# A change to a kernel

A Trainium2 kernel in raw Bass. Each change is traced through the code before it is run; then its result is given, and at the end why.

## The inputs

From the reference program:

~~~python
kernel_name = 'mk_vit_tower_cls_d1_tok_img768_r4_8ad60f'
~~~

The reference program's inputs, by name, type and shape:

~~~text
x: float32 [64, 3, 224, 224]
cls_tok: float32 [1, 1, 192]
L0_tok_W: float32 [192, 768]
L0_tok_b: float32 [192]
L0_attn_W_in: float32 [192, 768]
L0_attn_conv_w: float32 [4, 384, 384]
L0_attn_conv_b: float32 [384]
L0_attn_W_x: float32 [384, 32]
L0_attn_W_dt: float32 [384, 384]
L0_attn_b_dt: float32 [384]
L0_attn_A_log: float32 [384, 16]
L0_attn_D: float32 [384]
L0_attn_W_out: float32 [384, 192]
L0_attn_gamma: float32 [192]
L0_attn_beta: float32 [192]
L0_ffn_switch_w: float32 [192, 8]
L0_ffn_switch_b: float32 [8]
L0_ffn_w1: float32 [8, 192, 768]
L0_ffn_b1: float32 [8, 768]
L0_ffn_w2: float32 [8, 768, 192]
L0_ffn_b2: float32 [8, 192]
~~~

## The kernel

This version passes the check below. Parts that the changes do not touch are left out, as marked.

~~~python
from contextlib import ExitStack
import concourse.bass as bass
from concourse import mybir
F32 = mybir.dt.float32
I32 = mybir.dt.int32
BF16 = mybir.dt.bfloat16
U32 = mybir.dt.uint32
ALU = mybir.AluOpType
ACT = mybir.ActivationFunctionType
AX = mybir.AxisListType
ds = bass.ds
P = 128
IMAGES = 64
PAIRS = IMAGES // 2
PATCHES = 196
L = PATCHES + 1
TOK = IMAGES * L
N2 = 2 * L
H0 = 99
HSTEP = L - H0
DIM = 192
DLO = DIM - P
PD = 768
KP = PD // P
INNER = 384
MB = INNER // P
NS = 16
# ... lines 28 to 33 left out
COLS = 2 * IMAGES
# ... lines 35 to 44 left out
FOLDED = range(6)
SUMS = NS - len(FOLDED)
C_ON_POOL = (0, 2, 4, 6, 8, 10)
C_ON_DVE = tuple(s for s in range(NS) if s not in C_ON_POOL)
PIECES = (0, 2, 3)
POOL_SET = 8 + 2 * GRING
def need(eng, sem, count):
    if not isinstance(count, int) or count > 0:
        eng.wait_ge(sem, count)
def sums_until(s):
    return s + 1 - sum(1 for k in FOLDED if 2 * k <= s)
def build(nc, x, cls_tok, tok_w, tok_b, w_inx, w_zlo, w_zhi, conv_w, conv_b, w_x, w_dt, b_dt, a_log, d_skip, w_out, gamma,
# ... lines 57 to 60 left out
    with ExitStack() as ctx:
        def sb(name, shape, dt=F32):
            return ctx.enter_context(nc.sbuf_tensor(name, shape, dt))
        def sem(name):
            return ctx.enter_context(nc.semaphore(name))
        ident = sb("ident", [P, P])
        wtok = sb("wtok", [P, KP, DIM])
        v_lo = sb("v_lo", [P, TAPS, INNER])
        v_hi = sb("v_hi", [P, 2, INNER])
        wz_lo = sb("wz_lo", [P, INNER])
        wz_hi = sb("wz_hi", [DLO, INNER])
        wx = sb("wx", [P, MB, 4, 2 * NS])
        pick = sb("pick", [P, 2 * NS, P], BF16)
        wdt = sb("wdt", [P, MB, INNER])
        wout = sb("wout", [P, MB, DIM])
# ... lines 76 to 81 stand in the diff
        bet = sb("bet", [H0, DIM])
        sww_lo = sb("sww_lo", [P, E])
        sww_hi = sb("sww_hi", [DLO, E])
# ... lines 85 to 91 stand in the diff
            for k in shape:
                n *= k
            v = arena[0:parts, at[0]:at[0] + n]
            at[0] += n + n % 2
            if len(shape) == 2:
                v = v.rearrange("p (a b) -> p a b", a=shape[0])
            elif len(shape) == 3:
                v = v.rearrange("p (a b c) -> p a b c", a=shape[0], b=shape[1])
            elif len(shape) == 4:
                v = v.rearrange("p (a b c d) -> p a b c d", a=shape[0], b=shape[1], c=shape[2])
            return v
        patches = carve(P, KP, 2, L)
# ... lines 104 to 108 left out
        xz = [carve(P, 2 * MB, N2) for _ in range(2)]
        spv = carve(P, MB, N2)
        spe = carve(P, MB, N2)
        spl = carve(P, MB, N2)
        spt = carve(P, MB, N2)
        delta = [carve(P, MB, N2) for _ in range(2)]
        du = [carve(P, MB, N2) for _ in range(2)]
        bcf = carve(P, N2)
        c_copy = [carve(P, N2) for _ in C_ON_POOL]
        bc3 = [carve(P, L).bitcast(BF16) for _ in range(2)]
        y = carve(P, MB, N2)
        decay = [carve(P, MB, 2, L) for _ in range(A_BUFS)]
        hb_at = at[0]
        hb = [carve(P, MB, N2) for _ in range(B_BUFS)]
        rows = [carve(H0, 4, 2 * DIM) for _ in range(2)]
        h2_lo = carve(P, 4, H0)
        h2_hi = carve(DLO, 4, H0)
# ... lines 126 to 129 left out
        raw_taps = arena[:, hb_at:hb_at + TAPS * MB * INNER].rearrange("p (t k n) -> p t k n", t=TAPS, k=MB)
        raw_win = y.rearrange("p a b -> p (a b)")[:, 0:MB * DIM].rearrange("p (k n) -> p k n", k=MB)
        a_end = at[0]
        at[0] = 0
# ... lines 134 to 151 left out
        before = carve(H0, H0)
# ... lines 153 to 171 left out
        wp = [carve(P, FF + KF * DIM + KF) for _ in range(2)]
        w1h = [carve(DLO, FF) for _ in range(2)]
        b2r = [carve(P, DIM) for _ in range(2)]
        g_lo = [carve(P, TS) for _ in range(2)]
        g_hi = [carve(DLO, TS) for _ in range(2)]
# ... lines 177 to 183 stand in the diff
        ps_k = pb[5:7]
        ps_t = pb[7]
        ps_g = pb[3:5]
        s_const = sem("consts_landed")
        s_taps = sem("raw_taps_landed")
# ... lines 189 to 196 left out
        s_tokmm = sem("tok_product_done")
        s_hres = sem("residual_copied")
        s_h = sem("h_ready")
# ... lines 200 to 207 left out
        s_gev = sem("front_product_copied")
        s_x = sem("x_ready")
        s_z = sem("z_ready")
        s_bcrest = sem("bc_rest_ready")
        s_bcmid = sem("bc_second_part_ready")
        s_bc3 = sem("bc_parts_ready")
        s_bb = sem("b_spread")
        s_cb = sem("c_spread")
        s_spa = sem("softplus_abs")
        s_spe = sem("softplus_exp")
# ... lines 218 to 224 stand in the diff
        s_bx = sem("bx_ready")
        s_scan = sem("scan_done")
        s_mul = sem("hc_ready")
        s_mulp = sem("hc_by_gpsimd_ready")
        s_cc = sem("c_copied")
# ... lines 230 to 232 left out
        s_ysum = sem("state_sum_done")
        s_yev = sem("y_ready")
        s_ysz = sem("y_gated")
        s_opmm = sem("out_product_done")
# ... lines 237 to 283 left out
        BC, DT, Z = MB, MB + 1, 2 * MB + 1
        def bank(t):
            return ps_k[t - Z] if Z <= t < Z + 2 else ps_t
        def o_tile(c):
            return ps_k[c // 2][0:H0, (c % 2) * DIM:(c % 2 + 1) * DIM]
# ... lines 289 to 300 left out
        def _(sp):
            for dst, src in (
                (wtok[:, :, :], tok_w), (wz_lo[:, :], w_zlo), (wz_hi[:, :], w_zhi), (wdt[:, :, :], w_dt),
                (wout[:, :, :], w_out), (cb[:, :], conv_b), (bdt[:, :], b_dt), (dsk[:, :], d_skip), (neg_a[:, :, :], a_log),
                (tok_bias[:, 0, :], tok_b.partition_broadcast(H0)), (tok_bias[:, 1, :], tok_b.partition_broadcast(H0)),
# ... lines 306 to 308 left out
            ):
                sp.dma_start(dst, src).then_inc(s_const, 16)
# ... lines 311 to 313 left out
            sp.dma_start(tok_bias[0:1, 0, :], cls_tok).then_inc(s_clsrow, 16)
            def load_patches(n):
                need(sp, s_tokmm, 2 * n)
                sp.dma_start(patches[:, :, :, 1:L], x[ds(n, 1)].rearrange("o p k b n -> (o p) k b n")
                             if not isinstance(n, int) else x[n]).then_inc(s_patch, 16)
            def store_rows(n, r):
                sp.wait_ge(s_rows, n + 1)
                t = rows_dram[ds(n * N2, N2), :].rearrange("(b t) d -> t b d", b=2)
# ... lines 322 to 334 left out
            with sp.Fori(4, PAIRS - 3, 2) as i:
                body(i, 0, True)
                body(i + 1, 1, True)
            body(PAIRS - 2, 0, False)
            body(PAIRS - 1, 1, False)
            store_rows(PAIRS - 1, 1)
# ... lines 341 to 365 left out
            for r in range(2):
                sp.wait_ge(s_stored[r], 16 * PAIRS)
# ... lines 368 to 370 left out
        def _(pool):
            pool.memset(ident[:, :], 0.0).then_inc(s_pool0, 1)
            pool.memset(minus_half[:, :], -0.5).then_inc(s_pool0, 1)
            pool.wait_ge(s_pool0, 2)
            pool.affine_select(out=ident[:, :], in_=ident[:, :], compare_op=ALU.not_equal, fill=1.0, base=0,
                               pattern=[[-1, P]], channel_multiplier=1).then_inc(s_pool0, 1)
            def rstd(n, which):
                s_in, mv, rs, nb, s_out = ((s_ve1, mv1, rs1, nb1, s_rs1), (s_ve2, mv2, rs2, nb2, s_rs2),
                                           (s_ve3, mv3, rs3, nb3, s_rs3))[which - 1]
                pool.wait_ge(s_in, n + 1)
                pool.tensor_tensor(rs[:, :], mv[:, :, 1], minus_half[0:H0, :], ALU.pow).then_inc(s_pow[which - 1], 1)
                pool.wait_ge(s_pow[which - 1], n + 1)
                pool.tensor_tensor(nb[:, :], mv[:, :, 0], rs[:, :], ALU.mult).then_inc(s_out, 1)
            def times_c(n, s):
                x = C_ON_POOL.index(s)
                pool.wait_ge(s_scan, NS * n + s + 1)
                pool.wait_ge(s_cc, len(C_ON_POOL) * n + x + 1)
# ... lines 388 to 393 stand in the diff
                a, b = hb[2 * k % B_BUFS], hb[(2 * k + 1) % B_BUFS]
                pool.tensor_tensor(b[:, :, :], a[:, :, :], b[:, :, :], ALU.add).then_inc(s_fold, 1)
            def apply_gamma(n, r):
                pool.wait_ge(s_onorm, n + 1)
                v = rows[r][:, :, 0:DIM]
                pool.tensor_tensor(v, v, gam[:, :].unsqueeze(1).to_broadcast([H0, 4, DIM]), ALU.mult).then_inc(s_gam, 1)
            def gate_y(n, r):
                pool.wait_ge(s_yev, MB * (n + 1))
                pool.wait_ge(s_z, n + 1)
                pool.tensor_tensor(y[:, :, :], y[:, :, :], xz[r][:, MB:2 * MB, :], ALU.mult).then_inc(s_ysz, 1)
            def add_beta(n):
                pool.wait_ge(s_hres, n + 1)
                pool.tensor_tensor(hres[:, :, :], hres[:, :, :], bet[:, :].unsqueeze(1).to_broadcast([H0, 4, DIM]),
                                   ALU.add).then_inc(s_hbeta, 1)
            def add_residual(n, r):
                pool.wait_ge(s_gam, n + 1)
# ... lines 410 to 417 stand in the diff
                pool.tensor_tensor(du[r][:, :, :], delta[r][:, :, :], xz[r][:, 0:MB, :], ALU.mult).then_inc(s_du, 1)
            def body(i, r, front, tokens):
                back = not isinstance(i, int) or i >= 1
                o = 1 - r
                for j in range(NS):
                    if back:
# ... lines 424 to 426 left out
                            add_beta(i - 1)
                        if j == 5:
                            rstd(i - 1, 2)
                        if j == 6:
                            apply_gamma(i - 1, o)
# ... lines 432 to 452 stand in the diff
                body(i, 0, True, True)
                body(i + 1, 1, True, True)
            body(PAIRS - 2, 0, True, False)
            body(PAIRS - 1, 1, False, False)
            n = PAIRS - 1
            gate_y(n, 1)
            add_beta(n)
            rstd(n, 2)
            apply_gamma(n, 1)
            add_residual(n, 1)
            rstd(n, 3)
            pool.wait_ge(s_stored[0], 16 * PAIRS)
            pool.wait_ge(s_stored[1], 16 * PAIRS)
            pool.wait_ge(s_lg, PAIRS)
# ... lines 467 to 531 left out
        def _(act):
# ... lines 533 to 535 left out
            act.activation(neg_a[:, :, :], neg_a[:, :, :], ACT.Copy, scale=-1.0).then_inc(s_nega, 1)
            def decays(n, r, s):
                b = s % A_BUFS
                if s == 0:
                    act.wait_ge(s_delta, n + 1)
                need(act, s_scan, NS * n + s - A_BUFS + 1)
                for m in range(MB):
# ... lines 543 to 548 stand in the diff
                act.activation(hres[:, :, :], h[r][:, :, :], ACT.Copy).then_inc(s_hres, 1)
            def normalise(n, dst, src, rs, nb, s_rs, s_out):
                act.wait_ge(s_rs, n + 1)
                for c in range(4):
                    ins = act.activation(dst(c), src(c), ACT.Identity, scale=rs[:, c:c + 1], bias=nb[:, c:c + 1])
                ins.then_inc(s_out, 1)
# ... lines 555 to 563 left out
            def copy_front_t(n, b):
# ... lines 565 to 567 left out
                act.activation(t_lo[:, b, 1:L + 1], ps_k[b][:, 0:L], ACT.Copy)
                act.activation(t_hi[0:DLO, b, 1:L + 1], ps_k[b][0:DLO, L:2 * L], ACT.Copy)
                act.activation(t_hi[DLO:P, b, 0:L], ps_k[b][0:DLO, L:2 * L], ACT.Copy).then_inc(s_trf_copied, 1)
            def copy_c(n, s):
                x = C_ON_POOL.index(s)
                act.wait_ge(s_cb, NS * n + s + 1)
                need(act, s_mulp, len(C_ON_POOL) * (n - 1) + x + 1)
                act.activation(c_copy[x], ps_c[:, 0:N2], ACT.Copy).then_inc(s_cc, 1)
            def copy_product(n, r, t):
                act.wait_ge(s_gmm, 10 * n + t + 1)
                src = bank(t)[:, 0:N2]
                if t < BC:
                    if t == 0:
                        need(act, s_yev, MB * (n - 1))
                        need(act, s_du, n - 1)
                    ins = act.activation(xz[r][:, t, :], src, ACT.Identity, bias=cb[:, t:t + 1])
                elif t == BC:
                    need(act, s_cb, NS * (n - 1))
                    need(act, s_bc3, n)
                    act.activation(bcf, src, ACT.Copy)
                    ins = act.activation(bc3[r], src, ACT.Copy)
                elif t < Z:
# ... lines 590 to 596 stand in the diff
                        need(act, s_ysz, n - 1)
                    ins = act.activation(xz[r][:, MB + t - Z, :], src, ACT.Copy)
                ins.then_inc(s_gev, 1)
            def silu_x(n, r):
                act.wait_ge(s_gev, 10 * n + BC)
                act.activation(xz[r][:, 0:MB, :], xz[r][:, 0:MB, :], ACT.Silu).then_inc(s_x, 1)
            def silu_z(n, r):
                act.wait_ge(s_gev, 10 * (n + 1))
                act.activation(xz[r][:, MB:2 * MB, :], xz[r][:, MB:2 * MB, :], ACT.Silu).then_inc(s_z, 1)
            def softplus(n):
                act.wait_ge(s_gev, 10 * n + Z)
                act.activation(spe[:, :, :], spe[:, :, :], ACT.Exp, scale=-1.0).then_inc(s_spe, 1)
                act.wait_ge(s_spe, n + 1)
                act.activation(spl[:, :, :], spe[:, :, :], ACT.Ln, bias=1.0).then_inc(s_spl, 1)
            def copy_back_t(n, b):
# ... lines 612 to 614 left out
                act.activation(h2_lo[:, 2 * b:2 * b + 2, :], ps_t[:, 0:2 * H0], ACT.Copy)
                act.activation(h2_hi[:, 2 * b:2 * b + 2, :], ps_t[0:DLO, 2 * H0:4 * H0], ACT.Copy).then_inc(s_trb_copied, 1)
            def body(i, r, front, tokens):
                back = not isinstance(i, int) or i >= 1
                o = 1 - r
                n = i + 1
                for j in range(NS):
                    if j == 0:
                        copy_product(i, r, Z + 2)
                        if front:
                            copy_front_t(n, 0)
                            copy_front_t(n, 1)
                    if front:
                        for t in {2: (0,), 5: (1,), 7: (2,), 9: (BC,), 10: (DT,), 11: (DT + 1,), 12: (DT + 2,),
                                  14: (Z,), 15: (Z + 1,)}.get(j, ()):
                            copy_product(n, o, t)
                        if j == 7:
# ... lines 632 to 641 stand in the diff
                        row_norm(i - 1, o)
                    if back and j == 13:
                        copy_back_t(i - 1, 0)
                    if back and j == 13:
                        copy_back_t(i - 1, 1)
                    if j in C_ON_POOL:
                        copy_c(i, j)
                    if j + LEAD < NS:
                        decays(i, r, j + LEAD)
                    elif front:
                        decays(n, o, j + LEAD - NS)
# ... lines 653 to 661 stand in the diff
                copy_product(0, 0, t)
            softplus(0)
            front_norm(1, 1)
            for s in range(LEAD):
                decays(0, 0, s)
            for i in range(4):
                body(i, i % 2, True, True)
            with act.Fori(4, PAIRS - 3, 2) as i:
                body(i, 0, True, True)
# ... lines 671 to 676 stand in the diff
            copy_back_t(PAIRS - 1, 1)
            act.wait_ge(s_exin, 1)
            act.activation(ex, ex, ACT.Exp).then_inc(s_exout, 1)
            def tile_copies(k, r):
                act.wait_ge(s_mtr, k + 1)
                need(act, s_m1, KF * (k - 1))
                act.activation(g_lo[r], ps_t[:, 0:TS], ACT.Copy)
                act.activation(g_hi[r], ps_t[0:DLO, TS:2 * TS], ACT.Copy).then_inc(s_mtc, 1)
            def gelus(k, r):
                b1 = wp[r][:, FF + KF * DIM:]
                need(act, s_m2, 2 * (k - 1))
                for f in range(KF):
                    act.wait_ge(s_m1, KF * k + f + 1)
                    act.activation(hid[r][:, f, :], (ps_y + ps_g[0:1])[f % 4][:, 0:TS], ACT.Gelu,
                                   bias=b1[:, f:f + 1]).then_inc(s_hid, 1)
# ... lines 692 to 702 left out
        def _(pe):
            pe.wait_ge(s_taps, 32)
            n = 0
            for k in range(TAPS):
                for lo, m in ((0, P), (P, DLO)):
# ... lines 708 to 714 left out
            def tok(n, b, first, last):
                if first == 0:
                    if b == 0:
                        pe.wait_ge(s_patch, 16 * (n + 1))
                    need(pe, s_trf_copied, 2 * n)
# ... lines 720 to 727 stand in the diff
                if b == 0:
                    pe.wait_ge(s_hn, n + 1)
                need(pe, s_gev, 10 * (n - 1) + Z + 1 + b)
                for f in (1, 0):
                    c = f * HSTEP
                    pe.transpose(ps_k[b][:, c:c + H0], hn[:, 2 * b + f, 0:P], ident[0:H0, 0:H0])
                    mm = pe.transpose(ps_k[b][0:DLO, L + c:L + c + H0], hn[:, 2 * b + f, P:DIM], ident[0:H0, 0:H0])
                mm.then_inc(s_trf, 1)
            def product(n, r, t, first=0, last=6):
                o = bank(t)
                if first == 0:
                    if t == 0:
                        pe.wait_ge(s_trf_copied, 2 * (n + 1))
                    if t == BC:
                        pe.wait_ge(s_x, n + 1)
                    if t in (Z, Z + 1):
                        need(pe, s_h, min(n + 2, PAIRS) if isinstance(n, int) else n + 2)
                    elif t == Z + 2:
                        need(pe, s_lg, n - 1)
                        pe.wait_ge(s_gev, 10 * n + Z)
                    else:
                        need(pe, s_gev, 10 * n + t)
                if t < BC:
                    c = slice(t * P, (t + 1) * P)
                    for k in range(first, last):
                        if k < TAPS:
                            mm = pe.matmul(o[:, 0:N2], v_lo[:, k, c], t_lo[:, :, k:k + L], start=(k == 0), stop=False)
                        else:
                            k2 = k - TAPS
                            mm = pe.matmul(o[:, 0:N2], v_hi[:, k2, c], t_hi[:, :, 2 * k2:2 * k2 + L], start=False,
                                           stop=(k2 == 1))
                elif t == BC:
                    for k in range(MB):
                        mm = pe.matmul(o[:, 0:N2], wx[:, k].rearrange("p c n -> p (c n)"), xz[r][:, k, :], start=(k == 0),
                                       stop=(k == MB - 1))
                elif t < Z:
                    for k in range(MB):
                        mm = pe.matmul(o[:, 0:N2], wdt[:, k, (t - DT) * P:(t - DT + 1) * P], xz[r][:, k, :],
                                       start=(k == 0), stop=(k == MB - 1))
                else:
                    c = slice((t - Z) * P, (t - Z + 1) * P)
                    pe.matmul(o[:, 0:N2], wz_lo[:, c], t_lo[:, :, 1:L + 1], start=True, stop=False)
                    mm = pe.matmul(o[:, 0:N2], wz_hi[:, c], t_hi[0:DLO, :, 1:L + 1], start=False, stop=True)
                if last == 6:
                    mm.then_inc(s_gmm, 1)
            def spread_b(n, r, s):
                if s == 0:
                    pe.wait_ge(s_bc3, n + 1)
                need(pe, s_bx, NS * n + s)
                pe.matmul(ps_b[:, 0:N2], pick[:, s, :], bc3[r], start=True, stop=True).then_inc(s_bb, 1)
            def spread_c(n, r, s):
                c_used(pe, n if s else n - 1, (s - 1) % NS)
                pe.matmul(ps_c[:, 0:N2], pick[:, NS + s, :], bc3[r], start=True, stop=True).then_inc(s_cb, 1)
            def state_sum(n, s):
                if sums_until(s) == 1:
                    need(pe, s_yev, MB * n)
                if s // 2 in FOLDED:
                    pe.wait_ge(s_fold, len(FOLDED) * n + s // 2 + 1)
                else:
                    c_applied(pe, n, s)
                for m in range(MB):
# ... lines 789 to 794 stand in the diff
                    if isinstance(n, int) and n >= PAIRS - 2:
                        pe.wait_ge(s_gev, 10 * PAIRS)
                        pe.wait_ge(s_onorm, n)
                    else:
                        pe.wait_ge(s_trf_copied, 2 * (n + 3))
                for f in range(2):
                    c = b * L + f * HSTEP
                    for k in range(MB):
                        mm = pe.matmul(ps_k[b][0:H0, f * DIM:(f + 1) * DIM], y[:, k, c:c + H0], wout[:, k, :],
                                       start=(k == 0), stop=(k == MB - 1))
                mm.then_inc(s_opmm, 1)
            def back_t(n, r, b):
                if b == 0:
                    pe.wait_ge(s_rows, n + 1)
                    pe.wait_ge(s_gev, min(10 * (n + 2) + Z, 10 * PAIRS) if isinstance(n, int) else 10 * (n + 2) + Z)
                need(pe, s_trb_copied, 2 * n + b)
                for f in range(2):
                    src = rows[r][:, 2 * b + f, DIM:2 * DIM]
                    pe.transpose(ps_t[:, f * H0:(f + 1) * H0], src[:, 0:P], ident[0:H0, 0:H0])
                    mm = pe.transpose(ps_t[0:DLO, (2 + f) * H0:(3 + f) * H0], src[:, P:DIM], ident[0:H0, 0:H0])
# ... lines 815 to 822 left out
            def body(i, r, front, tokens):
                back = not isinstance(i, int) or i >= 1
                o = 1 - r
                n = i + 1
                for j in range(NS):
                    if back and j == 2:
                        out_product(i - 1, 0)
                    if back and j == 3:
                        out_product(i - 1, 1)
                    if back and j == 14:
                        router(i - 1)
                    if front:
                        for args in {0: ((0, 0, 3),), 1: ((0, 3, 6),), 2: ((1, 0, 1),), 3: ((1, 1, 2),), 4: ((1, 2, 6),),
                                     5: ((2, 0, 3),), 6: ((2, 3, 6),), 8: ((BC,),), 9: ((DT,),), 10: ((DT + 1,),),
                                     11: ((DT + 2,),), 13: ((Z,),), 14: ((Z + 1,),), 15: ((Z + 2,),)}.get(j, ()):
                            product(n, o, *args)
                    if tokens:
# ... lines 840 to 842 left out
                    if back and j == 12:
                        back_t(i - 1, o, 0)
                    if back and j == 13:
                        back_t(i - 1, o, 1)
                    if tokens and j == 15:
                        front_t(i + 2, 0)
                        front_t(i + 2, 1)
                    if j + 2 < NS:
                        spread_b(i, r, j + 2)
                    elif front:
                        spread_b(n, o, j + 2 - NS)
                    if j + 1 < NS:
                        spread_c(i, r, j + 1)
                    elif front:
                        spread_c(n, o, 0)
                    if j >= 2 and j % 2 == 0 and j // 2 - 1 in FOLDED:
# ... lines 859 to 864 stand in the diff
            pe.wait_ge(s_vcopy, VPROD + 2)
            tok(0, 0, 0, 2 * KP)
            tok(0, 1, 0, 2 * KP)
            front_t(0, 0)
            front_t(0, 1)
            tok(1, 0, 0, 2 * KP)
            tok(1, 1, 0, 2 * KP)
# ... lines 872 to 880 left out
            with pe.Fori(4, PAIRS - 3, 2) as i:
                body(i, 0, True, True)
                body(i + 1, 1, True, True)
            body(PAIRS - 2, 0, True, False)
            body(PAIRS - 1, 1, False, False)
            n = PAIRS - 1
# ... lines 887 to 891 left out
            def rank(src):
                for half in range(2):
                    v = src.rearrange("p e c -> p (e c)")[:, half * 512:(half + 1) * 512]
                    pe.matmul(ps_k[half][0:H0, :], before, v, start=True, stop=True)
                    mm = pe.matmul(ps_g[half][0:H0, :], every, v, start=True, stop=True)
                mm.then_inc(s_ranked, 1)
            pe.wait_ge(s_pool0, 3 + POOL_SET + 2)
            pe.wait_ge(s_lg, PAIRS)
            pe.wait_ge(s_ohr, 1)
            rank(oh)
            with pe.Fori(0, BISECT, 1) as t:
                pe.wait_ge(s_cnt, t + 1)
                pe.matmul(ps_y[0][0:H0, 0:E], every, cnt, start=True, stop=True).then_inc(s_bis, 1)
            pe.wait_ge(s_cnt, BISECT + 1)
            pe.matmul(ps_y[0][0:H0, 0:E], every, cnt, start=True, stop=True).then_inc(s_bis, 1)
            pe.wait_ge(s_tie, 1)
            rank(sel)
            def tile_t(k, g):
                pe.wait_ge(s_gat[g], 64 * ((k - g) // GRING + 1) if isinstance(k, int) else 64 // GRING * (k - g) + 64)
                need(pe, s_mtc, k)
                for f in range(2):
                    pe.transpose(ps_t[:, f * P:(f + 1) * P], grow[g][:, f, DIM:DIM + P], ident[:, :])
                    mm = pe.transpose(ps_t[0:DLO, TS + f * P:TS + (f + 1) * P], grow[g][:, f, DIM + P:2 * DIM], ident[:, :])
                mm.then_inc(s_mtr, 1)
            def hidden(k, r):
                pe.wait_ge(s_w[r], 48 * ((k - r) // 2 + 1) if isinstance(k, int) else 24 * (k - r) + 48)
                pe.wait_ge(s_mtc, k + 1)
                for f in range(KF):
                    o = (ps_y + ps_g[0:1])[f % 4][:, 0:TS]
                    need(pe, s_hid, KF * k + f - 3)
                    c = slice(f * P, (f + 1) * P)
                    pe.matmul(o, wp[r][:, c], g_lo[r], start=True, stop=False)
                    pe.matmul(o, w1h[r][:, c], g_hi[r], start=False, stop=True).then_inc(s_m1, 1)
            def expert_out(k, r):
                w2 = wp[r][:, FF:FF + KF * DIM].rearrange("p (f d) -> p f d", f=KF)
                need(pe, s_mbias, k)
                for f in range(2):
                    for c in range(KF):
                        if f == 0:
                            pe.wait_ge(s_hid, KF * k + c + 1)
                        mm = pe.matmul(ps_k[f][:, 0:DIM], hid[r][:, c, f * P:(f + 1) * P], w2[:, c, :], start=(c == 0),
# ... lines 933 to 947 left out
        def _(dve):
# ... lines 949 to 951 left out
            for b in range(A_BUFS):
                ins = dve.memset(decay[b][:, :, :, 0:1], 0.0)
            ins.then_inc(s_dve0, 1)
            n = 0
            for k in range(TAPS):
# ... lines 957 to 960 left out
                o = v_hi[0:DLO, k // 2, :] if k % 2 == 0 else v_hi[DLO:P, k // 2, :]
                dve.tensor_copy(o, ps_g[n % 2][0:DLO, 0:INNER]).then_inc(s_vcopy, 1)
                n += 1
            dve.wait_ge(s_const, 16 * CONSTS)
            dve.wait_ge(s_clsrow, 16)
            dve.memset(rows[0][:, :, :], 0.0).then_inc(s_vcopy, 1)
            dve.memset(rows[1][:, :, :], 0.0).then_inc(s_vcopy, 1)
            dve.memset(pick[:, :, :], 0.0).then_inc(s_pick, 1)
            dve.wait_ge(s_pool0, 3)
# ... lines 970 to 984 stand in the diff
                for c in range(4):
                    ins = dve.bn_stats(st[:, c, :], src(c))
                ins.then_inc(s_st, 1)
                dve.wait_ge(s_clsrow, 16)
                dve.wait_ge(s_st, n + 1)
                for c in range(4):
                    ins = dve.bn_aggr(mv[:, c, :], st[:, c, :])
                ins.then_inc(s_mv, 1)
                dve.wait_ge(s_mv, n + 1)
# ... lines 994 to 1000 stand in the diff
                    dve.wait_ge(s_du, n + 1)
                dve.wait_ge(s_bb, NS * n + s + 1)
                u, m = (s - B_BUFS, n) if s >= B_BUFS else (s - B_BUFS + NS, n - 1)
                if u % 2 == 0 and u // 2 in FOLDED:
                    need(dve, s_fold, len(FOLDED) * m + u // 2 + 1)
                else:
                    need(dve, s_ysum, SUMS * m + sums_until(u))
                dve.tensor_tensor(hb[s % B_BUFS][:, :, :], du[r][:, :, :],
                                  ps_b[:, 0:N2].unsqueeze(1).to_broadcast([P, MB, N2]), ALU.mult).then_inc(s_bx, 1)
            def scan(n, s):
                b, a = s % B_BUFS, s % A_BUFS
                dve.wait_ge(s_a, NS * n + s + 1)
                dve.wait_ge(s_bx, NS * n + s + 1)
                v = hb[b].rearrange("p m t -> p (m t)")
                dve.tensor_tensor_scan(v, decay[a].rearrange("p m b t -> p (m b t)"), v, 0.0, ALU.mult,
                                       ALU.add).then_inc(s_scan, 1)
            def times_c(n, s):
                dve.wait_ge(s_scan, NS * n + s + 1)
# ... lines 1019 to 1041 stand in the diff
            def row_stats(n, r):
                stats(n, lambda c: rows[r][:, c, 0:DIM], st3, mv3, s_h2, s_st3, s_mv3, s_ve3)
            def take_logits(n):
                dve.wait_ge(s_lgmm, n + 1)
                dve.tensor_tensor(logits[:, ds(4 * n, 4), :], ps_t[0:H0, 0:4 * E].rearrange("p (c e) -> p c e", c=4),
                                  swb[:, :].unsqueeze(1).to_broadcast([H0, 4, E]), ALU.add).then_inc(s_lg, 1)
            def softplus_t(n):
# ... lines 1049 to 1064 stand in the diff
                for j in range(NS):
                    scan(i, j)
                    if j + 1 < NS:
                        bx(i, r, j + 1)
                    elif front:
                        bx(i + 1, o, 0)
# ... lines 1071 to 1079 stand in the diff
                            row_stats(i - 1, o)
# ... lines 1081 to 1100 stand in the diff
            with dve.Fori(4, PAIRS - 3, 2) as i:
                body(i, 0, True, True)
                body(i + 1, 1, True, True)
# ... lines 1104 to 1111 stand in the diff
            steps = [0]
            def link(ins):
                steps[0] += 1
                ins.then_inc(s_d, 1)
                dve.wait_ge(s_d, steps[0])
            def by_column(v):
                return v.unsqueeze(1).to_broadcast([H0, E, COLS])
            def by_expert(v):
                return v.unsqueeze(2).to_broadcast([H0, E, COLS])
            def last(v):
                return v.unsqueeze(2).to_broadcast([H0, COLS, E])
            dve.wait_ge(s_stored[0], 16 * PAIRS)
            dve.wait_ge(s_stored[1], 16 * PAIRS)
            dve.wait_ge(s_pool0, 3 + POOL_SET + 2)
            dve.wait_ge(s_lg, PAIRS)
            link(dve.tensor_reduce(exv, logits[:, :, :], AX.X, ALU.max))
            dve.tensor_tensor(ex, logits[:, :, :], last(exv), ALU.subtract).then_inc(s_exin, 1)
            dve.wait_ge(s_exout, 1)
            link(dve.tensor_reduce(exv, ex, AX.X, ALU.max))
            link(dve.tensor_reduce(rsum, ex, AX.X, ALU.add))
            link(dve.reciprocal(rsum, rsum))
            link(dve.tensor_tensor(prob, exv, rsum, ALU.mult))
            sel_c = sel.rearrange("p e c -> p (e c)").rearrange("p (c e) -> p c e", e=E)
            link(dve.tensor_tensor(sel_c, ex, last(exv), ALU.is_ge))
            link(dve.tensor_tensor(sel_c, sel_c, weights8.unsqueeze(1).to_broadcast([H0, COLS, E]), ALU.mult))
            link(dve.tensor_reduce(vmax, sel_c, AX.X, ALU.max))
            link(dve.tensor_tensor(oh, sel_c.rearrange("p c e -> p e c"), by_column(vmax), ALU.is_equal))
            link(dve.tensor_tensor(oh, oh, by_column(valid), ALU.mult))
            dve.tensor_tensor(member, oh, by_column(prob), ALU.mult).then_inc(s_ohr, 1)
            def ranks(times):
                dve.wait_ge(s_ranked, times)
                for e in range(E):
                    c = (e % 4) * COLS
                    ins = dve.tensor_tensor_scan(tot[:, e, :], one_cols, ps_g[e // 4][0:H0, c:c + COLS], 0.0, ALU.mult,
                                                 ALU.add)
                link(ins)
                for half in range(2):
                    v = slice(half * 4, half * 4 + 4)
                    ins = dve.tensor_tensor(place[:, v, :], tot[:, v, :], ps_g[half][0:H0, :].rearrange(
                        "p (e c) -> p e c", e=4), ALU.subtract)
                link(ins)
                for half in range(2):
                    v = slice(half * 4, half * 4 + 4)
                    ins = dve.tensor_tensor(place[:, v, :], place[:, v, :], ps_k[half][0:H0, :].rearrange(
                        "p (e c) -> p e c", e=4), ALU.add)
                link(ins)
# ... lines 1158 to 1160 left out
            link(dve.tensor_scalar(n_e, n_e, float(TS - 1), None, ALU.add))
# ... lines 1162 to 1164 left out
            link(dve.tensor_tensor_scan(tile_end, one_cols[:, 0:E], tiles_e, 0.0, ALU.mult, ALU.add))
            link(dve.tensor_tensor(base_e, tile_end, tiles_e, ALU.subtract))
            link(dve.tensor_scalar(base_e, base_e, float(TS), None, ALU.mult))
            link(dve.tensor_tensor(place, place, by_expert(base_e), ALU.add))
            link(dve.tensor_tensor(place, place, oh, ALU.mult))
            link(dve.tensor_reduce(destf, place.rearrange("p e c -> p c e"), AX.X, ALU.add))
# ... lines 1171 to 1175 left out
            link(dve.scalar_tensor_tensor(out=destf, in0=destf, scalar=float(SC), in1=vmax, op0=ALU.mult, op1=ALU.add))
            link(dve.tensor_scalar(vmax, valid, -65536.0, 65536.0, ALU.mult, ALU.add))
            link(dve.tensor_tensor(destf, destf, vmax, ALU.add))
            link(dve.tensor_copy(desti, destf))
            link(dve.tensor_tensor(tile_cmp, tile_no.unsqueeze(2).to_broadcast([1, TILES, E]),
                                   tile_end[0:1, :].unsqueeze(1).to_broadcast([1, TILES, E]), ALU.is_ge))
            link(dve.tensor_reduce(tile_no, tile_cmp, AX.X, ALU.add))
# ... lines 1183 to 1196 left out
            def halve(t):
                c = [base + PER * t]
                def chain(ins):
                    c[0] = c[0] + 1
                    ins.then_inc(s_d, 1)
                    dve.wait_ge(s_d, c[0])
                chain(dve.tensor_tensor(mid_t, lo_t, hi_t, ALU.add))
                chain(dve.tensor_scalar(mid_t, mid_t, 0.5, None, ALU.mult))
                chain(dve.tensor_tensor(sel, member, by_expert(mid_t), ALU.is_ge))
                dve.tensor_reduce(cnt, sel, AX.X, ALU.add).then_inc(s_cnt, 1)
                dve.wait_ge(s_bis, t + 1)
                total = ps_y[0][0:H0, 0:E]
                dve.scalar_tensor_tensor(out=lo_c, in0=total, scalar=float(CAP), in1=mid_t, op0=ALU.is_ge, op1=ALU.mult)
                chain(dve.scalar_tensor_tensor(out=hi_c, in0=total, scalar=float(CAP), in1=mid_t, op0=ALU.is_ge,
                                               op1=ALU.add))
# ... lines 1212 to 1223 left out
            dve.tensor_reduce(cnt, sel, AX.X, ALU.add).then_inc(s_cnt, 1)
            dve.wait_ge(s_bis, BISECT + 1)
            link(dve.tensor_scalar(room, ps_y[0][0:H0, 0:E], -1.0, float(CAP), ALU.mult, ALU.add))
            link(dve.tensor_tensor(sel, member, by_expert(lo_t), ALU.is_equal))
            dve.tensor_tensor(sel, sel, oh, ALU.mult).then_inc(s_tie, 1)
            ranks(2)
            link(dve.tensor_tensor(place, place, by_expert(room), ALU.is_lt))
            link(dve.tensor_tensor(place, place, sel, ALU.mult))
            link(dve.tensor_tensor(sel, member, by_expert(lo_t), ALU.is_gt))
            link(dve.tensor_tensor(place, place, sel, ALU.add))
            link(dve.tensor_reduce(vmax, place.rearrange("p e c -> p c e"), AX.X, ALU.add))
            link(dve.tensor_tensor(gates[:, :, 0], prob, vmax, ALU.mult))
            link(dve.tensor_scalar(vmax, vmax, -1.0, 1.0, ALU.mult, ALU.add))
            dve.tensor_tensor(gates[:, :, 1], prob, vmax, ALU.mult).then_inc(s_gate, 1)
# ... lines 1238 to 1244 left out
            def kept_input(k, g, r):
                dve.wait_ge(s_gat[g], 64 * ((k - g) // GRING + 1) if isinstance(k, int) else 64 // GRING * (k - g) + 64)
                for f in range(2):
                    ins = dve.scalar_tensor_tensor(out=mt[r][:, f, :], in0=grow[g][:, f, DIM:2 * DIM],
                                                   scalar=ggate[g][:, f, 1:2], in1=grow[g][:, f, 0:DIM], op0=ALU.mult,
                                                   op1=ALU.add)
                ins.then_inc(s_keepx, 1)
            def finish(k, g, r):
# ... lines 1253 to 1255 left out
                for f in range(2):
                    dve.wait_ge(s_m2, 2 * k + f + 1)
                    ins = dve.tensor_tensor(mo[r][:, f, :], ps_k[f][:, 0:DIM], b2r[r], ALU.add)
                ins.then_inc(s_mbias, 1)
                dve.wait_ge(s_mbias, k + 1)
                dve.wait_ge(s_keepx, k + 1)
                for f in range(2):
                    ins = dve.scalar_tensor_tensor(out=mo[r][:, f, :], in0=mo[r][:, f, :], scalar=ggate[g][:, f, 0:1],
                                                   in1=mt[r][:, f, :], op0=ALU.mult, op1=ALU.add)
                ins.then_inc(s_mo[g], 1)
# ... lines 1266 to 1280 left out
def kernel(x, cls_tok, L0_tok_W, L0_tok_b, L0_attn_W_in, L0_attn_conv_w, L0_attn_conv_b, L0_attn_W_x, L0_attn_W_dt,
# ... lines 1282 to 1299 left out
    xt = a(x).reshape(PAIRS, 2, 3, side, 16, side, 16).transpose(0, 2, 4, 6, 1, 3, 5)
    xt = xt.reshape(PAIRS, KP, P, 2, PATCHES).transpose(0, 2, 1, 3, 4)
    arrays = {
        "x": xt,
        "cls_tok": a(cls_tok).reshape(1, DIM),
        "tok_w": blocks(a(L0_tok_W).T, KP),
# ... lines 1306 to 1332 left out
~~~

## The check

Each version is built for the chip and then run in the instruction-level simulator with its race detector on. The run must end, and the outputs must be finite and agree with the reference within bounds. A version can fail by a data race, a semaphore race, a deadlock, NaN or inf, wrong values, a read of memory that it has not written, or a refusal by the build. The simulator fills memory that was never written with NaN and refuses most reads of bytes that still belong to an earlier tile.

## Change 1, to the kernel above

~~~diff
--- before.py
+++ after.py
@@ -76,6 +76,7 @@
         cb = sb("cb", [P, MB])
         bdt = sb("bdt", [P, MB])
         dsk = sb("dsk", [P, MB])
+        skip_diag = sb("skip_diag", [P, MB, P])
         neg_a = sb("neg_a", [P, MB, NS])
         tok_bias = sb("tok_bias", [H0, 2, DIM])
         gam = sb("gam", [H0, DIM])
@@ -85,7 +86,7 @@
         swb = sb("swb", [H0, E])
         minus_half = sb("minus_half", [P, 4])
         logits = sb("logits", [H0, COLS, E])
-        arena = sb("arena", [P, 42500])
+        arena = sb("arena", [P, 42400])
         at = [0]
         def carve(parts, *shape):
             n = 1
@@ -177,7 +178,8 @@
         hid = [carve(P, KF, TS) for _ in range(2)]
         mo = [carve(P, 2, DIM) for _ in range(2)]
         mt = [carve(P, 2, DIM) for _ in range(2)]
-        assert max(a_end, at[0]) <= 42500, (a_end, at[0])
+        print("ARENA", a_end, at[0])
+        assert max(a_end, at[0]) <= 42400, (a_end, at[0])
         pb = [ctx.enter_context(nc.psum_tensor(f"bank{i}", [P, 512], F32)) for i in range(8)]
         ps_y = pb[0:3]
         ps_b, ps_c = pb[3:5]
@@ -218,7 +220,7 @@
         s_spt = sem("softplus_rounded")
         s_spc = sem("softplus_rest")
         s_spl = sem("softplus_ln")
-        s_spd = sem("softplus_sum")
+        s_spd = sem("softplus_e_added")
         s_delta = sem("delta_ready")
         s_du = sem("du_ready")
         s_a = sem("decay_ready")
@@ -388,6 +390,17 @@
                 v = hb[s % B_BUFS]
                 pool.tensor_tensor(v[:, :, :], v[:, :, :], c_copy[x].unsqueeze(1).to_broadcast([P, MB, N2]),
                                    ALU.mult).then_inc(s_mulp, 1)
+            def split_bc(n, r, step):
+                half, last = slice(DLO, P), slice(P - 2 * NS, P)
+                if step == 0:
+                    pool.wait_ge(s_gev, 10 * n + BC + 1)
+                    pool.tensor_tensor(bcf[half], bcf[half], bc3[r][half], ALU.subtract).then_inc(s_bcrest, 1)
+                elif step == 1:
+                    pool.wait_ge(s_bcrest, n + 1)
+                    pool.tensor_copy(bc3[r][half], bcf[half]).then_inc(s_bcmid, 1)
+                else:
+                    pool.wait_ge(s_bcmid, n + 1)
+                    pool.tensor_tensor(bc3[r][last], bcf[last], bc3[r][last], ALU.subtract).then_inc(s_bc3, 1)
             def fold(n, k):
                 c_applied(pool, n, 2 * k)
                 c_applied(pool, n, 2 * k + 1)
@@ -410,8 +423,11 @@
                 pool.wait_ge(s_hbeta, n + 1)
                 pool.tensor_tensor(rows[r][:, :, 0:DIM], rows[r][:, :, 0:DIM], hres[:, :, :], ALU.add).then_inc(s_h2, 1)
             def softplus_rest(n):
+                pool.wait_ge(s_spe, n + 1)
+                pool.tensor_tensor(spv[:, :, :], spv[:, :, :], spe[:, :, :], ALU.add).then_inc(s_spd, 1)
                 pool.wait_ge(s_spt, n + 1)
-                pool.tensor_tensor(spt[:, :, :], spe[:, :, :], spt[:, :, :], ALU.subtract).then_inc(s_spc, 1)
+                pool.wait_ge(s_spd, n + 1)
+                pool.tensor_tensor(spv[:, :, :], spv[:, :, :], spt[:, :, :], ALU.subtract).then_inc(s_spc, 1)
             def make_du(n, r):
                 pool.wait_ge(s_delta, n + 1)
                 need(pool, s_bx, NS * (n - 1))
@@ -432,21 +448,25 @@
                             add_residual(i - 1, o)
                         if j == 8:
                             rstd(i - 1, 3)
+                    if front and 9 <= j < 12:
+                        split_bc(i + 1, o, j - 9)
                     if front and j == 13:
                         softplus_rest(i + 1)
                     if j in C_ON_POOL:
                         times_c(i, j)
+                    if front and j == 13:
+                        make_du(i + 1, o)
                     if tokens and j == 13:
                         rstd(i + 2, 1)
-                    if front and j == 13:
-                        make_du(i + 1, o)
                     if j % 2 and j // 2 in FOLDED:
                         fold(i, j // 2)
             pool.wait_ge(s_dve0, CLEAR)
             rstd(0, 1)
-            rstd(1, 1)
+            for step in range(3):
+                split_bc(0, 0, step)
             softplus_rest(0)
             make_du(0, 0)
+            rstd(1, 1)
             for i in range(4):
                 body(i, i % 2, True, True)
             with pool.Fori(4, PAIRS - 3, 2) as i:
@@ -543,6 +563,18 @@
                     d = delta[r][:, m, :].rearrange("p (b t) -> p b t", b=2)[:, :, 1:L]
                     ins = act.activation(decay[b][:, m, :, 1:L], d, ACT.Exp, scale=neg_a[:, m, s:s + 1])
                 ins.then_inc(s_a, 1)
+            def take_y(n):
+                act.wait_ge(s_ysum, SUMS * (n + 1))
+                need(act, s_opmm, 2 * n)
+                for m in range(MB):
+                    act.activation(y[:, m, :], ps_y[m][:, 0:N2], ACT.Copy).then_inc(s_yev, 1)
+            def embed(n, r, b):
+                need(act, s_hres, n - 1)
+                act.wait_ge(s_tokmm, 2 * n + b + 1)
+                ins = act.activation(h[r][:, 2 * b:2 * b + 2, :], ps_k[b][0:H0, 0:2 * DIM].rearrange(
+                    "p (f d) -> p f d", f=2), ACT.Copy)
+                if b:
+                    ins.then_inc(s_h, 1)
             def copy_residual(n, r):
                 need(act, s_h2, n)
                 act.wait_ge(s_h, n + 1)
@@ -590,7 +622,7 @@
                     m = t - DT
                     if m == 0:
                         need(act, s_delta, n)
-                    act.activation(spv[:, m, :], src, ACT.Identity, bias=bdt[:, m:m + 1])
+                    act.activation(spv[:, m, :], src, ACT.Relu, bias=bdt[:, m:m + 1])
                     ins = act.activation(spe[:, m, :], src, ACT.Abs, bias=bdt[:, m:m + 1])
                 else:
                     if t == Z:
@@ -632,10 +664,14 @@
                             silu_x(n, o)
                         if j == 12:
                             softplus(n)
+                    if tokens and j in (11, 12):
+                        embed(i + 2, r, j - 11)
                     if j == 7:
                         silu_z(i, r)
                     if j == 9:
                         copy_residual(i, r)
+                    if back and j == 1:
+                        take_y(i - 1)
                     if back and j == 6:
                         out_norm(i - 1, o)
                     if back and j == 9:
@@ -653,9 +689,13 @@
                     if tokens and j == 14:
                         front_norm(i + 2, r)
             act.wait_ge(s_dve0, CLEAR)
+            embed(0, 0, 0)
+            embed(0, 0, 1)
             front_norm(0, 0)
             copy_front_t(0, 0)
             copy_front_t(0, 1)
+            embed(1, 1, 0)
+            embed(1, 1, 1)
             for t in range(Z + 2):
                 if t == BC:
                     silu_x(0, 0)
@@ -671,6 +711,7 @@
                 body(i + 1, 1, True, True)
             body(PAIRS - 2, 0, True, False)
             body(PAIRS - 1, 1, False, False)
+            take_y(PAIRS - 1)
             out_norm(PAIRS - 1, 1)
             row_norm(PAIRS - 1, 1)
             copy_back_t(PAIRS - 1, 0)
@@ -720,8 +761,11 @@
                     need(pe, s_onorm, n - 2)
                 for a in range(first, last):
                     f, c = a // KP, a % KP
+                    if c == 0:
+                        pe.matmul(ps_k[b][0:H0, f * DIM:(f + 1) * DIM], ident[0:H0, 0:H0], tok_bias[:, f, :], start=True,
+                                  stop=False)
                     mm = pe.matmul(ps_k[b][0:H0, f * DIM:(f + 1) * DIM], patches[:, c, b, f * HSTEP:f * HSTEP + H0],
-                                   wtok[:, c, :], start=(c == 0), stop=(c == KP - 1))
+                                   wtok[:, c, :], start=False, stop=(c == KP - 1))
                 if last == 2 * KP:
                     mm.then_inc(s_tokmm, 1)
             def front_t(n, b):
@@ -789,6 +833,9 @@
                     mm = pe.matmul(ps_y[m][:, 0:N2], ident[:, :], hb[s % B_BUFS][:, m, :], start=(sums_until(s) == 1),
                                    stop=(s == NS - 1))
                 mm.then_inc(s_ysum, 1)
+            def skip_term(r):
+                for m in range(MB):
+                    pe.matmul(ps_y[m][:, 0:N2], skip_diag[:, m, :], xz[r][:, m, :], start=False, stop=False)
             def out_product(n, b):
                 if b == 0:
                     pe.wait_ge(s_ysz, n + 1)
@@ -859,6 +906,8 @@
                         state_sum(i, j - 1)
                     if j // 2 not in FOLDED:
                         state_sum(i, j)
+                    if j == 13:
+                        skip_term(r)
             pe.wait_ge(s_const, 16 * CONSTS)
             pe.wait_ge(s_pool0, 3)
             pe.wait_ge(s_dve0, CLEAR)
@@ -970,15 +1019,10 @@
             dve.wait_ge(s_pick, 1)
             for q in PIECES:
                 v = slice(q * 2 * NS, (q + 1) * 2 * NS)
-                ins = dve.tensor_copy(pick[v, :, :], ident[v, v].unsqueeze(2).to_broadcast([2 * NS, 2 * NS, P]))
+                dve.tensor_copy(pick[v, :, :], ident[v, v].unsqueeze(2).to_broadcast([2 * NS, 2 * NS, P]))
+            for m in range(MB):
+                ins = dve.tensor_scalar(skip_diag[:, m, :], ident[:, :], dsk[:, m:m + 1], None, ALU.mult)
             ins.then_inc(s_dve0, 1)
-            def embed(n, r):
-                need(dve, s_hres, n - 1)
-                for b in range(2):
-                    dve.wait_ge(s_tokmm, 2 * n + b + 1)
-                    ins = dve.tensor_tensor(h[r][:, 2 * b:2 * b + 2, :], ps_k[b][0:H0, 0:2 * DIM].rearrange(
-                        "p (f d) -> p f d", f=2), tok_bias[:, :, :], ALU.add)
-                ins.then_inc(s_h, 1)
             def stats(n, src, st, mv, s_in, s_st, s_mv, s_ve):
                 if s_in is not None:
                     dve.wait_ge(s_in, n + 1)
@@ -994,7 +1038,6 @@
                 dve.tensor_scalar(mv[:, :, 0], mv[:, :, 0], -1.0, None, ALU.mult)
                 dve.tensor_scalar(mv[:, :, 1], mv[:, :, 1], EPS, None, ALU.add).then_inc(s_ve, 1)
             def front_stats(n, r):
-                embed(n, r)
                 stats(n, lambda c: h[r][:, c, :], st1, mv1, s_h, s_st1, s_mv1, s_ve1)
             def bx(n, r, s):
                 if s == 0:
@@ -1019,23 +1062,6 @@
                 dve.wait_ge(s_cb, NS * n + s + 1)
                 dve.tensor_tensor(hb[s % B_BUFS][:, :, :], hb[s % B_BUFS][:, :, :],
                                   ps_c[:, 0:N2].unsqueeze(1).to_broadcast([P, MB, N2]), ALU.mult).then_inc(s_mul, 1)
-            def split_bc(n, r, step):
-                half, last = slice(DLO, P), slice(P - 2 * NS, P)
-                if step == 0:
-                    dve.wait_ge(s_gev, 10 * n + BC + 1)
-                    dve.tensor_tensor(bcf[half], bcf[half], bc3[r][half], ALU.subtract).then_inc(s_bcrest, 1)
-                elif step == 1:
-                    dve.wait_ge(s_bcrest, n + 1)
-                    dve.tensor_copy(bc3[r][half], bcf[half]).then_inc(s_bcmid, 1)
-                else:
-                    dve.wait_ge(s_bcmid, n + 1)
-                    dve.tensor_tensor(bc3[r][last], bcf[last], bc3[r][last], ALU.subtract).then_inc(s_bc3, 1)
-            def take_y(n, r, m):
-                dve.wait_ge(s_ysum, SUMS * (n + 1))
-                if m == 0:
-                    need(dve, s_opmm, 2 * n)
-                dve.scalar_tensor_tensor(out=y[:, m, :], in0=xz[r][:, m, :], scalar=dsk[:, m:m + 1],
-                                         in1=ps_y[m][:, 0:N2], op0=ALU.mult, op1=ALU.add).then_inc(s_yev, 1)
             def out_stats(n):
                 dve.wait_ge(s_opmm, 2 * (n + 1))
                 stats(n, o_tile, st2, mv2, None, s_st2, s_mv2, s_ve2)
@@ -1049,16 +1075,11 @@
                 dve.wait_ge(s_spe, n + 1)
                 need(dve, s_delta, n)
                 dve.tensor_scalar(spt[:, :, :], spe[:, :, :], 1.0, -1.0, ALU.add, ALU.add).then_inc(s_spt, 1)
-            def softplus_sum(n, r):
+            def make_delta(n, r):
                 dve.wait_ge(s_spl, n + 1)
-                dve.scalar_tensor_tensor(out=spv[:, :, :].rearrange("p a b -> p (a b)"),
-                                         in0=spv[:, :, :].rearrange("p a b -> p (a b)"), scalar=0.0,
-                                         in1=spl[:, :, :].rearrange("p a b -> p (a b)"), op0=ALU.max,
-                                         op1=ALU.add).then_inc(s_spd, 1)
-                dve.wait_ge(s_spd, n + 1)
                 dve.wait_ge(s_spc, n + 1)
                 need(dve, s_a, NS * (n - 1))
-                dve.tensor_tensor(delta[r][:, :, :], spv[:, :, :], spt[:, :, :], ALU.add).then_inc(s_delta, 1)
+                dve.tensor_tensor(delta[r][:, :, :], spv[:, :, :], spl[:, :, :], ALU.add).then_inc(s_delta, 1)
             def body(i, r, front, tokens):
                 back = not isinstance(i, int) or i >= 1
                 o = 1 - r
@@ -1071,9 +1092,6 @@
                     if j in C_ON_DVE:
                         times_c(i, j)
                     if back:
-                        if j == 0:
-                            for m in range(MB):
-                                take_y(i - 1, o, m)
                         if j == 4:
                             out_stats(i - 1)
                         if j == 7:
@@ -1081,20 +1099,16 @@
                         if j == 14:
                             take_logits(i - 1)
                     if front:
-                        if 9 <= j < 12:
-                            split_bc(i + 1, o, j - 9)
                         if j == 12:
                             softplus_t(i + 1)
                         if j == 13:
-                            softplus_sum(i + 1, o)
-                    if tokens and j == 12:
+                            make_delta(i + 1, o)
+                    if tokens and j == 13:
                         front_stats(i + 2, r)
             front_stats(0, 0)
             front_stats(1, 1)
-            for step in range(3):
-                split_bc(0, 0, step)
             softplus_t(0)
-            softplus_sum(0, 0)
+            make_delta(0, 0)
             bx(0, 0, 0)
             for i in range(4):
                 body(i, i % 2, True, True)
@@ -1104,8 +1118,6 @@
             body(PAIRS - 2, 0, True, False)
             body(PAIRS - 1, 1, False, False)
             n = PAIRS - 1
-            for m in range(MB):
-                take_y(n, 1, m)
             out_stats(n)
             row_stats(n, 1)
             take_logits(n)
~~~

### Trace

1. The hunks in order.
- New SBUF tensor `skip_diag` [128, 3, 128] fp32; `arena` goes from 42500 to 42400 columns, with the assert and a print.
- `s_spd` is renamed.
- GpSimd gains `split_bc` (`bcf`, `bc3`, `s_gev`, `s_bcrest`, `s_bcmid`, `s_bc3`).
- `softplus_rest` now updates `spv` in two steps (`s_spe`, `s_spd`, `s_spt`, `s_spc`).
- GpSimd body: `split_bc` at j 9 to 11, `make_du` before `rstd(i+2, 1)`; in the prologue `rstd(1, 1)` comes last.
- ScalarE gains `take_y` (`ps_y` to `y`) and `embed` (`ps_k` to `h`); `spv` is written with Relu; the new calls stand at j 11, 12 and 1, in the prologue and in the tail.
- TensorE `tok` starts each group with an identity matmul of `tok_bias`; `skip_term` adds into `ps_y` at j 13.
- VectorE builds `skip_diag`, loses `embed`, `split_bc` and `take_y`; `softplus_sum` becomes `make_delta`; `front_stats` moves to j 13.

2. Space. `skip_diag` adds 3·128·4 = 1536 bytes a partition and the arena gives back 400, net +1136. The full list of carves is left out, so the assert cannot be evaluated; the total is not summed here.

3. Legality. GpSimd's new operands `bcf`, `bc3`, `spv`, `spe`, `spt` are all arena carves in SBUF. The new matmuls have fp32 operands on both sides: `ident[0:99, 0:99]` against `tok_bias[:, f, :]` [99, 192], and `skip_diag[:, m, :]` against `xz[r][:, m, :]`, 394 columns, within one bank. ScalarE reads PSUM and writes SBUF.

4. Accumulation in `tok`. The f = 1 bias matmul has `start=True` and clears the bits of the bank after the six f = 0 matmuls. The Trainium skill, PSUM page, states that matmuls start and complete in program order and that the first flag clears bits, not data. The f = 0 result stays readable. `tok_bias` is covered by `pe.wait_ge(s_vcopy, VPROD + 2)`, whose last increments follow `dve.wait_ge(s_clsrow, 16)`.

5. `skip_term(r)` at j 13. FOLDED covers states 0 to 11, summed at j = 2, 4, …, 12, so the group opened at j 2 and closes at s = 15. The term lands inside it. `xz[r][:, 0:3]` was awaited by `pe.wait_ge(s_x, n + 1)` one body earlier. Its overwrite by `copy_product(n+2, r, 0)` waits `need(act, s_yev, MB * (n - 1))`, which is 3(n+1) for the old pair; `s_yev` follows `s_ysum` at 10(n+1), from a matmul issued after `skip_term`. `skip_diag` is covered by `s_dve0` at CLEAR, whose increment moves to the last `tensor_scalar`.

6. `take_y(i-1)` at ScalarE j 1. Can it block? `s_ysum` ≥ 10i comes from TensorE j 15 of body i−1. `s_opmm` ≥ 2(i−1) came from j 2 and 3 of body i−1. ScalarE j 2 then runs `copy_product(i+1, o, 0)` with `s_yev` ≥ 3i, which is met. The overwrite of `y` follows `gate_y(i-2)` through `s_ysz` and `s_opmm`. No cycle.

7. Softplus values. Before: max(v,0) + spl + (spe − spt). After: relu(v) + spe − spt + spl. These are the same terms. Relu is in every table set.

8. Softplus order, pair n. The write of `spv` by `copy_product` waits `s_delta` ≥ n, after `make_delta(n-1)` read it. GpSimd reads `spv` after `s_spe` ≥ n+1, which follows `act.wait_ge(s_gev, 10 * n + Z)`, Z = 7. That increment sits on the Abs after the last Relu on the same ScalarE queue. The next write of `spe` follows `s_delta`, then `s_spc`, then `s_spd`. `softplus_t` waits `s_delta` ≥ n before it overwrites `spt`. Closed by those counts.

9. `split_bc` on GpSimd. The Trainium skill, GPSIMD page, warns that consecutive instructions are no barrier between cores. Each step here waits on the one before (`s_bcrest`, `s_bcmid`). Step 0 waits `s_gev` ≥ 10n+4, given by ScalarE j 9, which needs nothing from GpSimd after j 8. The next ScalarE write waits `s_bc3` ≥ n. `spread_b(n, o, 0)` at TensorE j 14 finds `s_bc3` from GpSimd j 11.

10. Prologue order. GpSimd: `rstd(0,1)`, `split_bc(0)`, `softplus_rest(0)`, `make_du(0)`, `rstd(1,1)`. ScalarE: embeds of pair 0, `front_norm(0,0)`, `copy_front_t`, embeds of pair 1, products, `softplus(0)`, and only then `front_norm(1,1)`. VectorE: `front_stats(1,1)` needs `s_h` ≥ 2, given before the products. TensorE `product(0, Z)` needs `s_h` ≥ 2, also given. No cycle.

11. Steady order at j 11 to 14. VectorE j 13 runs `make_delta(i+1)` and then `front_stats(i+2)`. GpSimd j 13 runs `softplus_rest`, `make_du` (needs `s_delta` ≥ i+2) and `rstd` (needs `s_ve1` ≥ i+3). These match. ScalarE `embed(i+2, r, 0)` at j 11 needs `s_tokmm` ≥ 2i+5. The TensorE steps of the `tok` calls (lines 840 to 842) are left out. `need(act, s_hres, i+1)` is met by `copy_residual(i)` at j 9. The write of `ps_k[0]` at TensorE j 13 waits `s_h` ≥ i+3, which is attached to the second embed.

12. Waits lost with VectorE `embed`. The old `embed(1,1)` stood behind `stats(0)` on VectorE, and `stats(1)` behind it. Now `front_stats(1,1)` depends on ScalarE `embed(1,1,1)`, which comes after `front_norm(0,0)` in ScalarE's order. Does `bn_aggr` into `mv1` for pair 1 follow GpSimd's read of `mv1` for pair 0? The chain: `nb` write increments `s_rs1` = 1; `act.wait_ge(s_rs, n + 1)`; later the embed increments `s_h` = 2; `dve.wait_ge(s_in, 2)`. Ordered. For pair 2 in body 0: `rstd(1,1)`, `front_norm(1,1)` in the prologue, embed at j 12, `s_h` = 3. The later trips repeat this through j 14 of the body before.

13. Does the ScalarE write of `h[r]` for pair i+2 follow the readers of pair i? `bn_stats` of pair i leads through `s_ve1` and `s_rs1` to `front_norm(i)`. That ScalarE read increments `s_hn`, TensorE's `front_t` waits on it, and ScalarE later waits for those transposes in the left-out lines of `copy_front_t`. `copy_residual` is covered by `s_hres`. The `rs1` overwrite by `rstd(1,1)` follows `s_ve1` = 2, then `s_h` = 2, then `s_tokmm` = 4, then `s_trf_copied` ≥ 2, which is after `front_norm(0,0)`.

14. Bank conflicts. The two embeds read `ps_k[0]` and `ps_k[1]`, separate banks, each after its `s_tokmm` count. VectorE's read of `ps_k` in `out_stats` precedes `s_onorm`, on which `tok` waits. In the pair loop `ps_y` now has ScalarE as its only reader, and `state_sum` waits `s_yev` ≥ 3n before it reopens the group.

15. Last trips. `body(30, 0, True, False)` and `body(31, 1, False, False)` skip the embeds; `s_h` ends at 32, matching `min(n + 2, PAIRS)`. The tail `take_y(31)` needs `s_ysum` ≥ 320 and `s_opmm` ≥ 62, and brings `s_yev` to 96 for `gate_y(31, 1)`.

16. Weighing. No printed line shows a fault. What remains open is the arena assert at 42400, the SBUF total, and the unseen placement of `tok`. The riskiest new access is the TensorE read of `xz[r]` in `skip_term`, closed by `need(act, s_yev, MB * (n - 1))`. The forecast is a pass.

Verdict before the run: it passes the check (chance of passing: 66 in 100).

### Result

The version failed with a data race.

~~~text
RaceCondition: Serialization hazard (Pool instruction with Q7 core 0 reading SBUF partitions 96-111 then Pool instruction with Q7 core 6 reading SBUF partitions 96-111): the earlier instruction is Pool instruction #13 and engine Pool is only synchronized with Pool instructions through #12 when the current instruction issues; two Q7 cores both reading, or both writing, the same 16 SBUF partitions at the same time can corrupt data and hang the Pool engine (seen on trn2 hardware). Make the Pool engine wait for the earlier instruction's completion before it issues the current one.
Earlier instruction:
I-345 :  PL TensorTensor wait:S[bc_second_part_ready]>=1 out=[dt.bfloat16@arena_set+8187156:[[84800, 32], [1, 394]]] in=[dt.float32@arena_set+4090820:[[42400, 32], [1, 394]], dt.bfloat16@arena_set+8187156:[[84800, 32], [1, 394]]] op=AluOpType.subtract  update:S[bc_parts_ready]++1
Current instruction:
I-347 :  PL TensorTensor wait:S[softplus_exp]>=1 out=[dt.float32@arena_set+10964:[[42400, 128], [1, 1182]]] in=[dt.float32@arena_set+10964:[[42400, 128], [1, 1182]], dt.float32@arena_set+12146:[[42400, 128], [1, 1182]]] op=AluOpType.add  update:S[softplus_e_added]++1
~~~

## Trying a fix

The message pairs Pool #13, step 2 of `split_bc(0, 0, 2)` on 32 partitions from 96, with the 128-partition add of `softplus_rest(0)`. Cores are counted from the operand's start, so core 0 reads 96-111 in the first and core 6 in the second. The add waits only for `s_spe`; nothing covers `s_bc3`. Moving `split_bc` to Pool set this off. The loop repeats it both ways: steps 0 and 1 start at 64; `times_c(i, 8)`, `fold(i, 4)` and `times_c(i, 10)` precede the three steps, and `fold(i, 4)`, `times_c(i, 10)` and `fold(i, 5)` follow them. A repair that keeps `split_bc` on Pool needs a completion wait or an explicit drain on each side. `split_bc` holds them all: with n = i + 1 the preceding counts are 6n - 1, 6n - 1 and 6n.

~~~diff
--- before.py
+++ after.py
@@ -395,11 +395,15 @@
                 if step == 0:
                     pool.wait_ge(s_gev, 10 * n + BC + 1)
+                    need(pool, s_mulp, len(C_ON_POOL) * n - 1)
                     pool.tensor_tensor(bcf[half], bcf[half], bc3[r][half], ALU.subtract).then_inc(s_bcrest, 1)
+                    pool.wait_ge(s_bcrest, n + 1)
                 elif step == 1:
-                    pool.wait_ge(s_bcrest, n + 1)
+                    need(pool, s_fold, len(FOLDED) * n - 1)
                     pool.tensor_copy(bc3[r][half], bcf[half]).then_inc(s_bcmid, 1)
+                    pool.wait_ge(s_bcmid, n + 1)
                 else:
-                    pool.wait_ge(s_bcmid, n + 1)
+                    need(pool, s_mulp, len(C_ON_POOL) * n)
                     pool.tensor_tensor(bc3[r][last], bcf[last], bc3[r][last], ALU.subtract).then_inc(s_bc3, 1)
+                    pool.wait_ge(s_bc3, n + 1)
             def fold(n, k):
                 c_applied(pool, n, 2 * k)
~~~

Every shifted Pool instruction now starts after its predecessor has completed and completes before its successor starts. For pair 0 the `need` counts are not positive and drop out; `s_gev` there follows `s_rs1` through `front_norm(0, 0)`. All new waits are for Pool's own earlier increments, so no cycle arises, and no space is added. The remaining risk is a second fault that this early stop hid, in `skip_term`, `embed` or the left-out placement of `tok`. Chance of passing: 77 in 100.

The patched version passed the check.

The run confirms the waits as a set; none was tested alone, and the patched version was not run on a chip. The patch cures the fault: Pool completes its earlier work before each change of start partition, in the prologue and the loop. It keeps `split_bc` on Pool and gives up the overlap between its steps and their Pool neighbours. The forecast's link from `s_rs1` to `s_gev` for pair 0 rests partly on left-out lines of `front_norm`.

## Why change 1 failed

Two Q7 cores must not both read, or both write, the same 16 partitions at once, even in unrelated buffers. The rule comes from the message, and the Trainium skill, GPSIMD page, states that consecutive Pool instructions are no barrier between cores. Before the change `split_bc` ran on VectorE, so these operands never met a Pool neighbour. The message reports corruption and hangs on trn2; a chip was not run.

The trace in hindsight. Step 9 went wrong. It cited the warning on Q7 cores, then answered it with "Each step here waits on the one before (`s_bcrest`, `s_bcmid`)". Among the GpSimd instructions it checked only the chain inside `split_bc` and left the GpSimd neighbours on other buffers unchecked. Step 10 listed `split_bc(0)` and `softplus_rest(0)` side by side, but tested only for a cycle.

The printed code showed both facts: `half` and `last` start at partitions 64 and 96, while `spv[:, :, :]` starts at 0, and the printed waits on `s_bc3` stood on TensorE and ScalarE, none on GpSimd. The patched version adds one there.

The change of partition range without a wait deserved an open question. Step 16 therefore named the wrong riskiest access, and its "No printed line shows a fault" was false. Step 4 also miscounts, without effect: with the bias matmul there are seven f = 0 matmuls, not six.

To carry over. When a change moves an instruction onto GpSimd or reorders one there, compare the partition range of each of its operands with the GpSimd instructions before and after it, in the prologue and the loop. Where the start partitions differ and the ranges overlap, look for a GpSimd wait that is met only after the earlier one has completed, or an explicit GpSimd drain between them, even if the buffers are unrelated.
